# A change to a kernel

A Trainium2 kernel in raw Bass. Each change is traced through the code before it is run; then its result is given, and at the end why.

## The inputs

The reference program's inputs, by name, type and shape:

~~~text
x: float32 [32, 128, 128]
ctx_768: float32 [32, 128, 96]
mask_BxS2_bk0: bool [32, 128]
L0_attn_Wq: float32 [128, 128]
L0_attn_bq: float32 [128]
L0_attn_Wk: float32 [128, 128]
L0_attn_bk: float32 [128]
L0_attn_Wv: float32 [128, 128]
L0_attn_bv: float32 [128]
L0_attn_Wo: float32 [128, 128]
L0_attn_bo: float32 [128]
L0_xattn_Wq: float32 [128, 128]
L0_xattn_bq: float32 [128]
L0_xattn_Wk: float32 [96, 128]
L0_xattn_bk: float32 [128]
L0_xattn_Wv: float32 [96, 128]
L0_xattn_bv: float32 [128]
L0_xattn_Wo: float32 [128, 128]
L0_xattn_bo: float32 [128]
L0_ffn_router_w: float32 [128, 8]
L0_ffn_router_b: float32 [8]
L0_ffn_routed_w1: float32 [8, 128, 64]
L0_ffn_routed_w3: float32 [8, 128, 64]
L0_ffn_routed_w2: float32 [8, 64, 128]
L0_ffn_shared_w1: float32 [2, 128, 64]
L0_ffn_shared_w3: float32 [2, 128, 64]
L0_ffn_shared_w2: float32 [2, 64, 128]
L1_attn_W_attn: float32 [128, 384]
L1_attn_b_attn: float32 [384]
L1_attn_W_proj: float32 [128, 128]
L1_attn_b_proj: float32 [128]
L1_xattn_ln_x_g: float32 [96]
L1_xattn_ln_x_b: float32 [96]
L1_xattn_ln_l_g: float32 [128]
L1_xattn_ln_l_b: float32 [128]
L1_xattn_qn_g: float32 [64]
L1_xattn_kn_g: float32 [64]
L1_xattn_Wq: float32 [128, 128]
L1_xattn_Wkv: float32 [256, 96]
L1_xattn_Wlkv: float32 [256, 128]
L1_xattn_Wo: float32 [128, 128]
L1_xattn_bo: float32 [128]
L1_ffn_router_w: float32 [128, 8]
L1_ffn_router_b: float32 [8]
L1_ffn_w1: float32 [8, 128, 512]
L1_ffn_b1: float32 [8, 512]
L1_ffn_w2: float32 [8, 512, 128]
L1_ffn_b2: float32 [8, 128]
~~~

## The kernel

This version passes the check below. Parts that the changes do not touch are left out, as marked.

~~~python
from contextlib import ExitStack
import math
import numpy as np
import concourse.bass as bass
from concourse import mybir
F32, F32R, U8, I32 = mybir.dt.float32, mybir.dt.float32r, mybir.dt.uint8, mybir.dt.int32
ACT, ALU, AX = mybir.ActivationFunctionType, mybir.AluOpType, mybir.AxisListType
P = 128
B, D, DC = 32, 128, 96
H, DH = 16, 8
GB = 4
NG = B // GB
GT = GB * P
# ... lines 14 to 23 left out
TB = 2
TT = TB * P
MOST = B * P // TT
N_TILES = 2 * B * P // TT + E1 - 1
ROW = P + 2
BLANKS = 4
N_ROUTED = -(-((E1 - 1) * B * P + N_TILES * TT) // (P * BLANKS)) * P * BLANKS
NOWHERE = 1 << 20
AW = ["q", "q2", "k", "k2", "v", "o"]
ATT = {"self": 0, "cross": 1, "causal": 2}
N_WEIGHTS = 3 * len(AW) * P
COL_LATENT = 3 * 4
COL_V0 = COL_LATENT + 6
COL_RELU = COL_V0 + 1
# ... lines 38 to 45 left out
C_ID, C_ONES, C_MASK = 0, P, 5 * P
# ... lines 47 to 61 left out
C_TILE_ROW = C_TILE + N_TILES
C_HOME = C_TILE_ROW + N_TILES
N_CONST = C_HOME + 2 * B
PHASE_SEMS = 70
def phase_semaphores(nc, ctx, phase, kind):
    numbers = sorted(nc.free_semaphores)[-2 * PHASE_SEMS:]
    own, other = (numbers[i * PHASE_SEMS:(i + 1) * PHASE_SEMS] for i in (phase % 2, 1 - phase % 2))
    free = iter(own)
    def sem(name):
        return ctx.enter_context(nc.semaphore(f"{kind}_{name}", num=next(free)))
    return sem, range(other[0], other[-1] + 1)
# ... lines 73 to 78 left out
        block = ctx.enter_context(nc.Block())
        consts_in, weights_in, rows_in, x_in = sem("consts_in"), sem("weights_in"), sem("rows_in"), sem("x_in")
        split, ones_zero, blank_made = sem("weights_hi_done"), sem("ones_zero"), sem("blank_made")
        turned = sem("weights_turned")
        @block.sync
        def _(sp):
            def load_group(sp, G, done):
                sp.dma_start(sb["x"][:, G * GT:(G + 1) * GT].rearrange("p (b d) -> p b d", d=D),
                             x[G * GB:(G + 1) * GB].rearrange("b p d -> p b d")).then_inc(done, 16)
            sp.dma_start(staged[:, :], consts[:, 0:N_CONST_R]).then_inc(consts_in, 16)
            load_group(sp, 0, x_in)
            sp.dma_start(staged_w[:, :], weights).then_inc(weights_in, 16)
            load_group(sp, 1, x_in)
            for G in range(2, NG):
                load_group(sp, G, ready["x"])
            for name, tile, src in later:
                sp.dma_start(sb[tile][:, :], src).then_inc(ready[name], 16)
            sp.wait_ge(blank_made, 2)
            sp.dma_start(routed.rearrange("(p n r) c -> p n (r c)", p=P, r=BLANKS),
                         sb["blank"][:, :, :].rearrange("p r c -> p (r c)").unsqueeze(1)
                         .broadcast_to([P, N_ROUTED // (P * BLANKS), BLANKS * ROW])).then_inc(ready["blank"], 16)
            sp.wait_ge(x_in, 32)
        @block.gpsimd
        def _(pool):
            pool.memset(sb["head_ones"][:, :, :], 0.0).then_inc(ones_zero, 1)
            pool.memset(sb["blank"][:, :, :], 0.0).then_inc(blank_made, 1)
            pool.wait_ge(blank_made, 1)
            pool.memset(sb["blank"][:, :, P].bitcast(I32), NOWHERE).then_inc(blank_made, 1)
            for m in sb["maxes"]:
                pool.memset(m[:, :], 0.0)
            for v in sb["v"]:
                pool.memset(v[:, :, :, :], 0.0)
            pool.wait_ge(ones_zero, 1)
            for j in range(U):
                pool.memset(sb["head_ones"][:, j, DH * j:DH * (j + 1)], 1.0)
        @block.scalar
        def _(act):
            act.dma_start(sb["const"][:, :], consts[:, N_CONST_R:N_CONST]).then_inc(rows_in, 16)
            act.dma_start(sb["cols"][:, :], cols).then_inc(rows_in, 16)
            act.dma_start(sb["rows"][:, :], rows).then_inc(rows_in, 16)
            w_out = weights.rearrange("p (a n c) -> p a n c", n=len(AW), c=P)[:, :, AW.index("o"), :]
            act.dma_start(sb["w_out"][:, :].rearrange("p (a c) -> p a c", c=P), w_out).then_inc(rows_in, 16)
            act.wait_ge(consts_in, 16)
            act.activation(sb["const_r"][:, :], staged[:, :], ACT.Copy)
            act.activation(sb["ident"][:, :], staged[:, C_ID:C_ID + P], ACT.Copy)
# ... lines 124 to 144 left out
            dve.tensor_copy(sb["w_hi"][:, :], staged_w[:, :]).then_inc(split, 1)
            dve.tensor_copy(sb["rows_hi"][:, :], sb["rows"][:, 0:N_ROWS_R]).then_inc(split, 1)
            dve.wait_ge(split, 2)
            dve.tensor_tensor(sb["w_lo"][:, :], staged_w[:, :], sb["w_hi"][:, :].bitcast(F32), ALU.subtract)
# ... lines 149 to 175 left out
def attention(nc, phase, kinds, sb, bank, context=None, x_ready=None):
    NBT, NGT = len(kinds) * B, len(kinds) * NG
    scale = float(DH) ** -0.5
    KEY, QUERY = 0, 1
    def kind(n):
        return kinds[n // B]
    def of_group(G):
        return kinds[G // NG]
    def weight(G, name, rows=P):
# ... lines 185 to 199 left out
    def x_group(G, tile="x"):
        return sb[tile][:, G % NG * GT:(G % NG + 1) * GT]
    S, T = bank[:, 0:2 * GT], bank[:, 2 * GT:6 * GT]
    OM, PB = bank[:, 6 * GT:7 * GT], bank[:, 7 * GT:8 * GT]
# ... lines 204 to 227 left out
    PIECES = ("k", "k2", "q", "q2", "v")
    pb_uses = count("PE", ("y", "x", "c") + PIECES)
# ... lines 230 to 232 left out
    with ExitStack() as ctx:
        def buf(name, shape, dt=F32):
            return ctx.enter_context(nc.sbuf_tensor(f"{kinds[0]}_{name}", shape, dt))
        sem, used_before = phase_semaphores(nc, ctx, phase, kinds[0])
# ... lines 237 to 263 left out
        pb_read = sem("pb_read")
        max_done, clipped = sem("max_done"), sem("clipped")
        recip_done, heads_done, x_kept = sem("recip_done"), sem("heads_done"), sem("x_kept")
        power_done, var_done, rstd_made, rstd_done = (sem("power_done"), sem("var_done"), sem("rstd_made"),
# ... lines 268 to 274 stand in the diff
        def rows_of(u):
            return slice(32 * u, 32 * u + 32)
        def batch_cols(n):
            return slice((n % GB) * P, (n % GB + 1) * P)
# ... lines 279 to 281 left out
        def _(pe):
            def split_matmul(out, l, r):
                pe.matmul(out, l[0], r[0], start=True, stop=False)
                pe.matmul(out, l[0], r[1], start=False, stop=False)
                return pe.matmul(out, l[1], r[0], start=False, stop=True)
# ... lines 287 to 417 left out
        def _(act):
# ... lines 419 to 446 left out
            def layernorm(G):
# ... lines 448 to 450 left out
                for b in range(GB):
                    op = act.activation(xn[:, b, :], x_of(GB * G + b), ACT.Identity,
                                        scale=rstd[:, b:b + 1], bias=shift_ln[:, b:b + 1])
                op.then_inc(xn_done, 1)
            def round_inputs(G):
                act.wait_ge(x_transposed, G + 1)
                act.activation(x_hi[:, :], PB, ACT.Copy).then_inc(x_hi_done, 1)
            def round_context(G):
                act.wait_ge(c_transposed, G - G0 + 1)
                act.activation(c_hi[:, :], PB[0:DC, :], ACT.Copy).then_inc(c_hi_done, 1)
            for step, i in steps("ACT"):
# ... lines 462 to 467 left out
                elif step in ("kh", "qh"):
                    hi_of(i, "kq".index(step[0]))
                elif step == "xh":
                    round_inputs(i)
                elif step == "ch":
# ... lines 473 to 478 stand in the diff
                dve.wait_ge(scored, 2 * n + pair + 1)
# ... lines 480 to 482 left out
                dve.tensor_reduce(out.rearrange("p j u -> p u j"), S.rearrange("p (u j k) -> p u j k", u=2, j=U),
                                  AX.X, ALU.max, negate=True).then_inc(max_done, 1)
            def clip_scores(n, pair):
                dve.wait_ge(keyed, 2 * (n - B0) + pair + 1)
                t = T[:, 2 * pair * GT:(2 * pair + 2) * GT]
                dve.tensor_scalar(t, t, CLAMP / scale, -CLAMP / scale, ALU.min, ALU.max).then_inc(clipped, 1)
# ... lines 489 to 514 left out
            def moments(G):
                if of_group(G) == "self" and G >= 2:
                    dve.wait_ge(x_ready, 16 * (NG - 2))
                if G >= NG:
                    dve.wait_ge(pb_read, pb_uses["y", GB * (G - NG) + GB - 1])
# ... lines 520 to 528 left out
            def input_lo(G):
                dve.wait_ge(x_hi_done, G + 1)
                dve.tensor_tensor(x_lo[:, :], PB, x_hi[:, :].bitcast(F32), ALU.subtract).then_inc(pb_read, 1)
# ... lines 532 to 538 stand in the diff
                dve.wait_ge(lo_done, remainders[("kl", "ql")[i], G])
                c = 2 * (G % NG) + i
                dve.tensor_reduce(sb["lo_sums"][:, c:c + 1], kq_lo[i][G % 2][:, :].bitcast(F32),
                                  AX.X, ALU.add).then_inc(lo_summed, 1)
# ... lines 543 to 548 stand in the diff
                    clip_scores(i, int(step[1]))
# ... lines 550 to 570 left out
        def _(pool):
            def reciprocal_deviation(G):
# ... lines 573 to 582 left out
                pool.wait_ge(rstd_made, G + 1)
# ... lines 584 to 591 stand in the diff
                last = max(pb_uses["kq"[i], G], pb_uses[("k2", "q2")[i], G])
                pool.wait_ge(pb_read, last)
# ... lines 594 to 596 left out
                pool.tensor_tensor(full[i][:, :], by_cos[i][:, :, :].rearrange("p b t -> p (b t)"),
                                   by_sin[i][:, :, :].rearrange("p b t -> p (b t)"), ALU.add).then_inc(full_done, 1)
            def lo_of(G, i):
                pool.wait_ge(hi_done, rounded[("kh", "qh")[i], G])
                if G > 1:
                    pool.wait_ge(shifted, 2 * (GB * G - GB))
                    if of_group(G - 2) == "cross":
                        pool.wait_ge(lo_summed, sums[("ks", "qs")[i], G - 2])
                pool.tensor_tensor(kq_lo[i][G % 2][:, :], full[i][:, :], kq_hi[i][G % 2][:, :].bitcast(F32),
                                   ALU.subtract).then_inc(lo_done, 1)
# ... lines 607 to 628 left out
            pool.sem_clear(used_before)
            pool.memset(power[:, :], -0.5).then_inc(power_done, 1)
            pool.wait_ge(power_done, 1)
            for step, i in steps("POOL"):
# ... lines 633 to 640 left out
                elif step in ("kl", "ql"):
                    lo_of(i, "kq".index(step[0]))
                elif step == "rs":
# ... lines 644 to 732 stand in the diff
    H1, H3, GATE, YT, TR, LG = ps[0:2], ps[2:4], ps[4], ps[5], ps[6], ps[7]
    cr = sb["const_r"]
# ... lines 735 to 740 stand in the diff
        def buf(name, shape, dt=F32):
            return ctx.enter_context(nc.sbuf_tensor(f"ffn0_{name}", shape, dt))
        sem, used_before = phase_semaphores(nc, ctx, phase, "ffn0")
        raw = sb["raw_ffn0"]
        w_hi, w_lo = buf("w_hi", [P, WU + E0], F32R), buf("w_lo", [P, WU + E0], F32R)
# ... lines 746 to 758 left out
        g_parts = [buf(f"g_parts{i}", [2 * E0, GT], F32R) for i in range(2)]
        silu = [buf(f"silu{i}", [P, GT]) for i in range(2)]
        gate = [buf(f"gate{i}", [P, GT]) for i in range(2)]
# ... lines 762 to 767 stand in the diff
        y_summed, y_back = sem("y_summed"), sem("y_back")
        x_hi_done, x_lo_done, e_done, g_done = sem("x_hi_done"), sem("x_lo_done"), sem("e_done"), sem("g_done")
        silu_done, gate_copied, y_copied = sem("silu_done"), sem("gate_copied"), sem("y_copied")
        stats_done, mean_done, shift_done, xn_done = sem("stats_done"), sem("mean_done"), sem("shift_done"), sem("xn_done")
        routed, x_added = sem("routed"), sem("x_added")
        product_done, gated, shared_done = sem("product_done"), sem("gated"), sem("shared_done")
        constants, var_done, rstd_done, passed = sem("constants"), sem("var_done"), sem("rstd_done"), sem("passed")
# ... lines 775 to 789 stand in the diff
            return hidden[k % 2] if k < NB - 1 else hidden[2]
        @block.tensor
        def _(pe):
            def split_matmul(out, l, r, start=True, stop=True):
                pe.matmul(out, l[0], r[0], start=start, stop=False)
                pe.matmul(out, l[0], r[1], start=False, stop=False)
                return pe.matmul(out, l[1], r[0], start=False, stop=stop)
            def weight(c, width=P):
                return w_hi[:, c:c + width], w_lo[:, c:c + width]
            def xs(n, cols=slice(0, GT)):
                return x_hi[n % 2][:, cols], x_lo[n % 2][:, cols]
            def up(it, n, k):
# ... lines 802 to 807 stand in the diff
                if i - 1 > 0:
                    pe.wait_ge(product_done, it * (2 * NB) + (i - 1))
                split_matmul(H3[i % 2][:, :], weight((NB + k) * P), xs(n)).then_inc(h3_made, 1)
# ... lines 811 to 816 stand in the diff
                pe.matmul(GATE[:, :], sel, g_parts[n % 2][:, :], start=True, stop=True).then_inc(gate_spread, 1)
# ... lines 818 to 827 left out
            def transpose_x(it, n):
                pe.wait_ge(xn_done, it * 2 + (n + 1))
                if n - 2 > 0:
# ... lines 831 to 841 stand in the diff
                    mm = split_matmul(LG[:, b * E0:(b + 1) * E0], xs(n, slice(b * P, (b + 1) * P)), weight(WU, E0))
                mm.then_inc(logits_made, 1)
            def transpose_gates(it, n):
                pe.wait_ge(routed, it * (2 * RS) + (RS * (n + 1)))
                for b in range(GB):
                    mm = pe.transpose(LG[0:2 * E0, b * P:(b + 1) * P], gate_parts[:, b, :].bitcast(F32), sb["ident"][:, :])
                mm.then_inc(g_transposed, 1)
# ... lines 849 to 854 stand in the diff
                    mm = pe.transpose(TR[:, b * P:(b + 1) * P], y[:, b * P:(b + 1) * P], sb["ident"][:, :])
                mm.then_inc(y_back, 1)
            def slot(it, n):
                if there(it, n + 1) and not there(it, n):
                    transpose_x(it, n + 1)
                for k in range(NB):
                    if there(it, n):
                        up(it, n, k)
                        if k < NB - 1:
                            spread_gate(it, n, k)
                    if k == 0 and there(it, n) and there(it, n + 1):
                        transpose_x(it, n + 1)
                    if k >= 2 and there(it, n):
                        down(it, n, k - 2)
                    elif k < 2 and there(it, n - 1):
# ... lines 870 to 880 stand in the diff
            def copy(out, src, done):
                act.activation(out, src, ACT.Copy).then_inc(done, 1)
            def make_silu(it, n, k):
# ... lines 884 to 887 left out
                act.activation(silu[i % 2][:, :], H1[i % 2][:, :], ACT.Silu).then_inc(silu_done, 1)
# ... lines 889 to 894 left out
            def normalise(it, G):
# ... lines 896 to 898 left out
                for b in range(GB):
# ... lines 900 to 905 stand in the diff
                        input_hi(it, n + 1)
                    if there(it, n):
                        make_silu(it, n, k)
                        if k < NB - 1:
                            copy_gate(it, n, k)
                    if k == 0 and there(it, n) and there(it, n + 1):
                        input_hi(it, n + 1)
                    if k == 1 and there(it, n - 1):
                        act.wait_ge(y_summed, it * (2 * NB) + (NB * n))
# ... lines 915 to 920 stand in the diff
                        act.wait_ge(g_transposed, it * 2 + (n + 2))
                        if n - 1 >= 0:
                            act.wait_ge(gate_spread, it * (2 * NB - 2) + ((NB - 1) * n))
                        copy(g_parts[(n + 1) % 2][:, :], LG[0:2 * E0, :], g_done)
            def input_hi(it, n):
                act.wait_ge(x_transposed, it * 2 + (n + 1))
# ... lines 927 to 935 stand in the diff
            def make_product(it, n, k):
# ... lines 937 to 948 left out
                dve.tensor_tensor(out[:, :], silu[i % 2][:, :], H3[i % 2][:, :], ALU.mult).then_inc(product_done, 1)
            def by_expert(x):
                return x.unsqueeze(2).broadcast_to([P, GB, E0])
            def route(it, n, steps):
                base = RS * n
                for s in steps:
# ... lines 955 to 991 left out
                    elif s == 17:
                        op = dve.tensor_tensor(gates[:, :, :], shares[:, 0, :, :], shares[:, 1, :, :], ALU.add)
                    elif s == 18:
                        op = dve.tensor_copy(gate_parts[:, :, 0:E0], gates[:, :, :])
                    else:
# ... lines 997 to 1003 stand in the diff
                    dve.wait_ge(shift_done, it * 2 + G)
# ... lines 1005 to 1016 left out
            def input_lo(it, n):
# ... lines 1018 to 1023 stand in the diff
                        input_lo(it, n + 1)
                    if there(it, n):
                        make_product(it, n, k)
# ... lines 1027 to 1033 stand in the diff
                        route(it, n + 1, range(7, 13))
                    if k == 2 and there(it, n + 2):
                        shift(it, n + 2)
                    if k == 3 and there(it, n + 1):
                        route(it, n + 1, range(13, RS))
                    if k == NB - 1 and there(it, n - 1):
                        dve.wait_ge(y_back, it * 2 + n)
# ... lines 1041 to 1049 stand in the diff
            def gate_hidden(it, n, k):
# ... lines 1051 to 1069 left out
            def second_exp(it, n):
                pool.wait_ge(routed, it * (2 * RS) + (RS * n + 13))
# ... lines 1072 to 1086 stand in the diff
            run(pool, slot)
def relu_experts(nc, phase, sb, ps, w, routed, returned, out):
    X = sb["x"]
    HT, YT, TI, TO = ps[0:2], ps[2:4], ps[4], ps[5]
    tile_src, tile_w, tile_b = sb["tile_src"], sb["tile_w"], sb["tile_b"]
    NX, NY, NW = 8, 4, 4
    with ExitStack() as ctx:
        def buf(name, shape, dt=F32):
            return ctx.enter_context(nc.sbuf_tensor(f"relu_{name}", shape, dt))
        sem, used_before = phase_semaphores(nc, ctx, phase, "relu")
        w_tile = [buf(f"w_tile{i}", [P, 2 * F1]) for i in range(NW)]
        slots = [buf(f"slots{i}", [P, TB, ROW]) for i in range(NX)]
        back = [buf(f"back{k}", [P, B * D]) for k in range(2)]
# ... lines 1100 to 1106 left out
        s_done = sem("s_done")
# ... lines 1108 to 1116 stand in the diff
            def transpose_in(t):
# ... lines 1118 to 1162 left out
        def _(act):
            def rectify(t, c, r):
# ... lines 1165 to 1168 left out
                act.activation(hidden[i % C1][:, :], HT[i % 2][:, 0:TT], ACT.Relu,
                               bias=sb["cols"][:, bass.ds(r + (COL_RELU + c), 1)]).then_inc(hidden_done, 1)
            def add_bias(t, r):
# ... lines 1172 to 1174 left out
                act.activation(y_t[t % 2][:, :], YT[t % 2][:, 0:TT], ACT.Identity,
                               bias=sb["cols"][:, bass.ds(r + (COL_RELU + C1), 1)]).then_inc(y_t_done, 1)
            r_before = None
            for t in range(N_TILES):
                r = act.value_load(tile_b[0:1, t:t + 1], min_val=0, max_val=(E1 - 1) * (C1 + 1))
                for c in range(C1):
                    rectify(t, c, r)
                    if c == 1 and t > 0:
# ... lines 1183 to 1188 stand in the diff
                dve.wait_ge(transposed, t + 1)
# ... lines 1190 to 1192 left out
            def weigh(t):
                dve.wait_ge(y_back, t + 1)
                if t >= NY:
                    dve.wait_ge(y_sent[t % NY], 16 * TB * (t // NY))
# ... lines 1197 to 1205 left out
            weigh(N_TILES - 1)
# ... lines 1207 to 1213 stand in the diff
                        .then_inc(x_added, 1)
        @block.gpsimd
        def _(pool):
            def send(t):
                pool.wait_ge(y_done, t + 1)
                for b in range(TB):
                    pool.indirect_dma_start(
                        returned[:, :], bass.IndirectOffsetOnAxis(ap=slots[t % NX][:, b, P:P + 1].bitcast(I32), axis=0),
                        y[t % NY][:, b, :], None, bounds_check=2 * B * P - 1, oob_is_err=False).then_inc(y_sent[t % NY], 16)
            pool.sem_clear(used_before)
            for t in range(N_TILES):
                send(t)
        @block.sync
        def _(sp):
            for t in range(N_TILES):
                at = sp.value_load(tile_w[0:1, t:t + 1], min_val=0, max_val=(E1 - 1) * P)
                if t >= NW:
                    sp.wait_ge(y_summed, C1 * (t - NW + 1))
                sp.dma_start(w_tile[t % NW][:, :], w[bass.ds(at, P), :]).then_inc(w_in[t % NW], 16)
                row = sp.value_load(tile_src[0:1, t:t + 1], min_val=0, max_val=N_ROUTED - TT)
                if t >= NX:
                    before = t - NX
                    sp.wait_ge(y_sent[before % NY], 16 * TB * (before // NY + 1))
                sp.dma_start(slots[t % NX][:, :, :], routed[bass.ds(row, TT), :].rearrange("(b p) r -> p b r", p=P))\
# ... lines 1238 to 1252 stand in the diff
    X = sb["x"]
    TR, PL, PC, KT, S, T, O, M = ps
    cr, cols = sb["const_r"], sb["cols"]
    ident, ident_r = sb["ident"][:, :], cr[:, C_ID:C_ID + P]
# ... lines 1257 to 1262 left out
    PB = 2 * GB
# ... lines 1264 to 1299 left out
        def buf(name, shape, dt=F32):
            return ctx.enter_context(nc.sbuf_tensor(f"latent_{name}", shape, dt))
        sem, used_before = phase_semaphores(nc, ctx, phase, "latent")
        raw = sb["raw_xattn1"]
        w_hi, w_lo = buf("w_hi", [P, 5 * P], F32R), buf("w_lo", [P, 5 * P], F32R)
        wo = raw[:, 5 * P:6 * P]
# ... lines 1306 to 1333 left out
        rows = [buf(f"rows{i}", [P, 2, GB, ROW]) for i in range(4)]
# ... lines 1335 to 1340 left out
        base, ranked, chosen = buf("base", [P, E1]), buf("ranked", [P, PB, E1]), buf("chosen", [P, 2, PB, E1])
# ... lines 1342 to 1363 left out
        neg_max_done, x_added = sem("neg_max_done"), sem("x_added")
# ... lines 1365 to 1367 left out
        ctx_loaded, passed = sem("ctx_loaded"), sem("passed")
# ... lines 1369 to 1377 left out
        block = ctx.enter_context(nc.Block())
# ... lines 1379 to 1407 left out
            def split_matmul(out, l, r, start=True, stop=True):
                pe.matmul(out, l[0], r[0], start=start, stop=False)
                pe.matmul(out, l[0], r[1], start=False, stop=False)
                return pe.matmul(out, l[1], r[0], start=False, stop=stop)
# ... lines 1412 to 1847 left out
            for step, i in steps("DVE"):
# ... lines 1849 to 1928 left out
        def _(sp):
            for G in range(NG):
                if G > 0:
                    sp.wait_ge(c_normal, G)
                sp.dma_start(ctx_in[:, :, :], t["ctx_768"][G * GB:(G + 1) * GB, :, :].rearrange("b p d -> p b d"))\
                    .then_inc(ctx_loaded, 16)
            for i in range(4):
                sp.wait_ge(scattered[i], SENT * len(range(i, NG, 4)))
def decoder(nc, t, out):
    with ExitStack() as ctx:
        def buf(name, shape, dt=F32):
            return ctx.enter_context(nc.sbuf_tensor(name, shape, dt))
        def sem(name):
            return ctx.enter_context(nc.semaphore(name))
        sb = {
            "x": buf("x_all", [P, B * D]),
            "const_r": buf("const_r", [P, N_CONST_R], F32R),
            "ident": buf("ident", [P, P]),
            "const": buf("const", [P, N_CONST - N_CONST_R]),
            "cols": buf("cols", [P, N_COLS]),
# ... lines 1949 to 1955 left out
        bank = ctx.enter_context(nc.psum_tensor("bank", [P, 8 * GT], F32))[:, :]
        ps = [bank[:, i * GT:(i + 1) * GT] for i in range(8)]
        ready = {name: sem(f"{name}_weights_in") for name in ("x", "blank", "ffn0", "xattn1")}
        routed = nc.dram_tensor("routed", (N_ROUTED, ROW), F32, kind="Internal").ap()
        returned = nc.dram_tensor("returned", (2 * B * P, D), F32, kind="Internal").ap()
        sb["blank"] = buf("blank", [P, BLANKS, ROW])
        with ExitStack() as early:
            def buf(name, shape, dt=F32):
                return early.enter_context(nc.sbuf_tensor(name, shape, dt))
# ... lines 1965 to 1973 left out
            load_setup(nc, t["x"], t["weights"], t["cols"], t["rows"], t["consts"],
                       [("ffn0", "raw_ffn0", t["w_ffn0"]), ("xattn1", "raw_xattn1", t["w_xattn1"]),
                        ("xattn1", "mask_by_row", t["mask_by_row"]), ("xattn1", "mask_by_col", t["mask_by_col"])],
                       sb, sem, ready, routed)
            with ExitStack() as kept:
# ... lines 1979 to 1992 stand in the diff
    c[:, C_ID:C_ID + P] = eye
# ... lines 1994 to 2004 left out
    c[:, C_DESCEND:C_DESCEND + E1] = E1 - np.arange(E1)
    c[:, C_FILL:C_FILL + MOST] = TT * np.arange(MOST)
# ... lines 2007 to 2013 stand in the diff
    hidden = np.triu(np.ones((P, P), np.float32), 1) * np.float32(MASKED)
# ... lines 2015 to 2017 left out
        for part in range(parts):
# ... lines 2019 to 2037 left out
    rows_of = lambda v: np.broadcast_to(v, (P, len(v)))
    pad = lambda w: np.concatenate([w, np.zeros((P - len(w),) + w.shape[1:], w.dtype)])
    wq, wk, wv, wo = (i["L0_attn_" + n].T for n in ("Wq", "Wk", "Wv", "Wo"))
    bq, bk = i["L0_attn_bq"], i["L0_attn_bk"]
    w = [wq, wq[:, half], wk, wk[:, half], wv, wo]
    cols = [bq, bq[half], bk, bk[half]]
# ... lines 2044 to 2059 left out
    rows = bo + [xa["bo"]] + bv + [i["L0_ffn_router_b"], i["L1_ffn_router_b"]]
# ... lines 2061 to 2064 left out
    w_ffn1 = np.concatenate([i["L1_ffn_w1"], i["L1_ffn_w2"].reshape(E1, C1, P, D).transpose(0, 2, 1, 3).reshape(E1, P, F1)],
                            2).reshape(E1 * P, 2 * F1)
# ... lines 2067 to 2095 left out
~~~

## The check

Each version is built for the chip and then run in the instruction-level simulator with its race detector on. The run must end, and the outputs must be finite and agree with the reference within bounds. A version can fail by a data race, a semaphore race, a deadlock, NaN or inf, wrong values, a read of memory that it has not written, or a refusal by the build. The simulator fills memory that was never written with NaN and refuses most reads of bytes that still belong to an earlier tile.

## Change 1, to the kernel above

~~~diff
--- before.py
+++ after.py
@@ -268,7 +268,7 @@
                                                       sem("rstd_done"))
         full_done, lo_done, k_masked, q_masked = sem("full_done"), sem("lo_done"), sem("k_masked"), sem("q_masked")
         max_clipped, biased, lo_summed = sem("max_clipped"), sem("biased"), sem("lo_summed")
-        ctx_loaded = sem("ctx_loaded")
+        ctx_loaded, keys_summed, keys_rounded = sem("ctx_loaded"), sem("keys_summed"), sem("keys_rounded")
         block = ctx.enter_context(nc.Block())
         B0 = kinds.index("cross") * B if "cross" in kinds else NBT
         G0 = B0 // GB
@@ -473,6 +473,9 @@
                     round_context(i)
                 elif step == "ln":
                     layernorm(i)
+            if "cross" in kinds:
+                act.wait_ge(keys_summed, NG)
+                act.activation(sb["key_hi"][:, :], sb["key_sums"][:, :], ACT.Copy).then_inc(keys_rounded, 1)
         @block.vector
         def _(dve):
             def head_max(n, pair):
@@ -532,7 +535,7 @@
             def context_sums(G):
                 dve.wait_ge(c_hi_done, G - G0 + 1)
                 dve.tensor_reduce(sb["key_sums"][:, G % NG * GB:(G % NG + 1) * GB],
-                                  PB[0:DC, :].rearrange("p (b k) -> p b k", k=P), AX.X, ALU.add)
+                                  PB[0:DC, :].rearrange("p (b k) -> p b k", k=P), AX.X, ALU.add).then_inc(keys_summed, 1)
             def context_lo(G):
                 dve.tensor_tensor(c_lo[:, :], PB[0:DC, :], c_hi[:, :].bitcast(F32), ALU.subtract).then_inc(pb_read, 1)
             def sum_lo(G, i):
@@ -543,6 +546,8 @@
             def add_output(n):
                 dve.wait_ge(out_projected, n + 1)
                 dve.wait_ge(biased, n // GB + 1)
+                if kind(n) == "cross":
+                    dve.wait_ge(x_kept, 16 * (n // GB - G0 + 1))
                 dve.tensor_tensor(x_of(n), PB[:, 0:P], x_of(n), ALU.add).then_inc(pb_read, 1)
             for step, i in steps("DVE"):
                 if step in ("x0", "x1"):
@@ -584,8 +589,6 @@
                 pool.tensor_tensor(shift_ln[:, :], shift_ln[:, :], rstd[:, :], ALU.mult).then_inc(rstd_done, 1)
             def add_bias(G):
                 pool.wait_ge(xn_done, G + 1)
-                if of_group(G) == "cross":
-                    pool.wait_ge(x_kept, 16 * (G - G0 + 1))
                 x = x_group(G)
                 pool.tensor_tensor(x, x, rows(G, 0).unsqueeze(1).broadcast_to([P, GB, P]), ALU.add).then_inc(biased, 1)
             def turned(G, i):
@@ -644,89 +647,27 @@
                     reciprocal_deviation(i)
                 elif step == "bo":
                     add_bias(i)
+            if "cross" in kinds:
+                pool.wait_ge(keys_rounded, 1)
+                pool.tensor_tensor(sb["key_lo"][:, :], sb["key_sums"][:, :], sb["key_hi"][:, :].bitcast(F32), ALU.subtract)
+                pool.wait_ge(lo_summed, 2 * NG)
+                pool.tensor_scalar(sb["zeros"][:, :], sb["lo_sums"][:, :], 0.0, None, ALU.mult)
         if "cross" in kinds:
             @block.sync
             def _(sp):
                 for G in range(NG):
-                    if G0:
-                        sp.wait_ge(pb_read, pb_uses["y", B0 - B + GB * G + GB - 1])
-                    sp.dma_start(x_group(G, "x_before"), x_group(G)).then_inc(x_kept, 16)
                     if G > 0:
                         sp.wait_ge(c_transposed, G)
                     sp.dma_start(ctx_in[:, :, :], context[G * GB:(G + 1) * GB, :, :].rearrange("b p d -> p b d"))\
                         .then_inc(ctx_loaded, 16)
-def uniform_guard(nc, phase, sb, ps):
-    a = ATT["cross"]
-    wv, wo = (slice((a * len(AW) + AW.index(n)) * P, (a * len(AW) + AW.index(n) + 1) * P) for n in "vo")
-    with ExitStack() as ctx:
-        def buf(name, shape, dt=F32):
-            return ctx.enter_context(nc.sbuf_tensor(f"guard_{name}", shape, dt))
-        sem, used_before = phase_semaphores(nc, ctx, phase, "guard")
-        key_hi, key_lo = buf("key_hi", [DC, B], F32R), buf("key_lo", [DC, B], F32R)
-        zeros, bad, ones, flag = buf("zeros", [P, 2 * NG]), buf("bad", [P, 1]), buf("ones", [P, P]), ps[0][:, 256:257].bitcast(I32)
-        found = buf("found", [P, 1])
-        v_mean, v_hi, v_lo = buf("v_mean", [P, B]), buf("v_hi", [P, B], F32R), buf("v_lo", [P, B], F32R)
-        y = buf("y", [B, D])
-        steps, ones_set, means_made, mean_copied = sem("steps"), sem("ones_set"), sem("means_made"), sem("mean_copied")
-        y_made, y_spread, y_added = sem("y_made"), sem("y_spread"), sem("y_added")
-        block = ctx.enter_context(nc.Block())
-        @block.gpsimd
-        def _(pool):
-            pool.sem_clear(used_before)
-            pool.memset(ones[:, :], 1.0).then_inc(ones_set, 1)
-        @block.vector
-        def _(dve):
-            dve.tensor_copy(key_hi[:, :], sb["key_sums"][:, :]).then_inc(steps, 1)
-            dve.tensor_scalar(zeros[:, :], sb["lo_sums"][:, :], 0.0, None, ALU.mult).then_inc(steps, 1)
-            dve.wait_ge(steps, 2)
-            dve.tensor_tensor(key_lo[:, :], sb["key_sums"][:, :], key_hi[:, :].bitcast(F32), ALU.subtract)\
-                .then_inc(steps, 1)
-            dve.tensor_reduce(bad[:, :], zeros[:, :], AX.X, ALU.add).then_inc(steps, 1)
-            dve.wait_ge(means_made, 1)
-            dve.tensor_copy(found[:, :], ps[1][:, 0:1]).then_inc(steps, 1)
-            dve.wait_ge(mean_copied, 2)
-            dve.tensor_tensor(v_lo[:, :], v_mean[:, :], v_hi[:, :].bitcast(F32), ALU.subtract).then_inc(steps, 1)
-            dve.wait_ge(steps, 6)
-            dve.tensor_tensor(flag[:, :], found[:, :], found[:, :], ALU.not_equal).then_inc(steps, 1)
-            dve.wait_ge(y_made, 1)
-            dve.tensor_tensor(y[:, :], ps[2][0:B, 0:D], sb["rows"][0:B, a * P:(a + 1) * P], ALU.add)\
-                .then_inc(steps, 1)
-            for g in range(NG):
-                dve.wait_ge(y_spread, g + 1)
-                cols = slice(g * GT, (g + 1) * GT)
-                dve.tensor_tensor(sb["x_before"][:, cols], ps[1 + g % 7][:, :], sb["x_before"][:, cols], ALU.add)\
-                    .then_inc(y_added, 1)
-            dve.wait_ge(steps, 8)
-            dve.wait_ge(y_added, NG)
-            dve.copy_predicated(sb["x"][:, :], flag.broadcast_to([P, B * D]), sb["x_before"][:, :])
-        @block.tensor
-        def _(pe):
-            def split_matmul(out, l, r):
-                pe.matmul(out, l[0], r[0], start=True, stop=False)
-                pe.matmul(out, l[0], r[1], start=False, stop=False)
-                return pe.matmul(out, l[1], r[0], start=False, stop=True)
-            pe.wait_ge(ones_set, 1)
-            pe.wait_ge(steps, 4)
-            split_matmul(ps[0][:, 0:B], (sb["w_hi"][0:DC, wv], sb["w_lo"][0:DC, wv]), (key_hi[:, :], key_lo[:, :]))
-            pe.matmul(ps[1][:, 0:1], ones[:, :], bad[:, :], start=True, stop=True).then_inc(means_made, 1)
-            pe.wait_ge(steps, 6)
-            split_matmul(ps[2][0:B, 0:D], (v_hi[:, :], v_lo[:, :]), (sb["w_hi"][:, wo], sb["w_lo"][:, wo]))\
-                .then_inc(y_made, 1)
-            pe.wait_ge(steps, 8)
-            for b in range(B):
-                if b == 7 * GB:
-                    pe.wait_ge(y_added, 1)
-                mm = pe.matmul(ps[1 + (b // GB) % 7][:, (b % GB) * P:(b % GB + 1) * P],
-                               sb["ident"][0:B, b:b + 1].broadcast_to([B, P]), y[:, :], start=True, stop=True)
-                if b % GB == GB - 1:
-                    mm.then_inc(y_spread, 1)
-        @block.scalar
-        def _(act):
-            act.wait_ge(means_made, 1)
-            act.activation(v_mean[:, :], ps[0][:, 0:B], ACT.Identity, scale=1.0 / P,
-                           bias=sb["cols"][:, COL_V0:COL_V0 + 1]).then_inc(mean_copied, 1)
-            act.wait_ge(mean_copied, 1)
-            act.activation(v_hi[:, :], v_mean[:, :], ACT.Copy).then_inc(mean_copied, 1)
+                    if G > 0:
+                        sp.wait_ge(biased, G0 + G)
+                        if G > 1:
+                            sp.wait_ge(x_kept, 16 * (G - 1))
+                        sp.dma_start(x_group(G - 1, "x_before"), x_group(G - 1)).then_inc(x_kept, 16)
+                sp.wait_ge(biased, G0 + NG)
+                sp.wait_ge(x_kept, 16 * (NG - 1))
+                sp.dma_start(x_group(NG - 1, "x_before"), x_group(NG - 1)).then_inc(x_kept, 16)
 def gated_experts(nc, phase, sb, ps, ready):
     NB = E0 // 2 + 1
     X = sb["x"]
@@ -735,6 +676,9 @@
     table = lambda c, n: sb["const"][:, c - N_CONST_R:c - N_CONST_R + n]
     first_wins = table(C_DESCEND, E0).unsqueeze(1).broadcast_to([P, GB, E0])
     router_b = sb["rows"][:, R_ROUTER0:R_ROUTER0 + E0]
+    wv = (ATT["cross"] * len(AW) + AW.index("v")) * P
+    w_out = sb["w_out"][:, ATT["cross"] * P:(ATT["cross"] + 1) * P]
+    EARLY = [YT, GATE, H1[1], H3[1]]
     WU = 2 * NB * P
     NH = 3
     with ExitStack() as ctx:
@@ -762,6 +706,12 @@
         product = [buf(f"product{i}", [P, GT]) for i in range(2)]
         hidden = [buf(f"hidden{i}", [P, GT]) for i in range(NH)]
         y = buf("y", [P, GT])
+        v_mean, ones, flag = buf("v_mean", [P, B]), buf("ones", [P, P]), buf("flag", [P, 1], I32)
+        found, y_mean = buf("found", [P, 1]), [buf(f"y_mean{i}", [P, GT]) for i in range(2)]
+        ones_set, mean_made, mean_copied, bad_spread = (sem("ones_set"), sem("mean_made"), sem("mean_copied"),
+                                                        sem("bad_spread"))
+        flagged, y_spread, y_first, y_mean_read = sem("flagged"), sem("y_spread"), sem("y_first"), sem("y_mean_read")
+        y_added, chosen = sem("y_added"), sem("chosen")
         split, split_lo = sem("weights_hi_done"), sem("weights_lo_done")
         x_transposed, logits_made, g_transposed = sem("x_transposed"), sem("logits_made"), sem("g_transposed")
         h1_made, h3_made, gate_spread = sem("h1_made"), sem("h3_made"), sem("gate_spread")
@@ -775,15 +725,10 @@
         RS = 20
         block = ctx.enter_context(nc.Block())
         def run(engine, slot):
-            for n in range(-2, 2):
-                slot(0, n)
-            with engine.Fori(0, 2) as it:
-                for n in range(2, 4):
-                    slot(it, n)
-            for n in range(6, NG + 1):
+            for n in range(-2, NG + 1):
                 slot(0, n)
         def there(it, G):
-            return not isinstance(it, int) or 0 <= G < NG
+            return 0 <= G < NG
         def columns(it, G, b=0, width=GT):
             return X[:, bass.ds(it * (2 * GT) + G * GT + b * P, width)]
         def hidden_of(n, k):
@@ -802,6 +747,9 @@
                 i = NB * n + k
                 if k == 0:
                     pe.wait_ge(x_lo_done, it * 2 + (n + 1))
+                if i == 0:
+                    pe.wait_ge(y_mean_read, 2)
+                    pe.wait_ge(flagged, 1)
                 if i - 1 > 0:
                     pe.wait_ge(silu_done, it * (2 * NB) + (i - 1))
                 split_matmul(H1[i % 2][:, :], weight(k * P), xs(n)).then_inc(h1_made, 1)
@@ -811,6 +759,8 @@
             def spread_gate(it, n, k):
                 if k == 0:
                     pe.wait_ge(g_done, it * 2 + (n + 1))
+                if n == 0 and k == 0:
+                    pe.wait_ge(y_first, 2)
                 if (NB - 1) * n + k > 0:
                     pe.wait_ge(gate_copied, it * (2 * NB - 2) + ((NB - 1) * n + k))
                 sel = cr[0:2 * E0, C_PAIR + k * P:C_PAIR + (k + 1) * P]
@@ -831,11 +781,31 @@
                     pe.wait_ge(x_added, it * 2 + (n - 2))
                 if n > 0:
                     pe.wait_ge(x_lo_done, it * 2 + n)
+                if n - 2 >= 0:
+                    pe.wait_ge(y_mean_read, min(n + 1, NG - 2))
                 for b in range(GB):
                     mm = pe.transpose(TR[:, b * P:(b + 1) * P], xn[:, b, :], sb["ident"][:, :])
                 mm.then_inc(x_transposed, 1)
+            def mean_of_values():
+                pe.wait_ge(ones_set, 1)
+                pe.matmul(H3[0][:, 0:2 * NG], ones[:, :], sb["zeros"][:, :], start=True, stop=True).then_inc(bad_spread, 1)
+                split_matmul(H1[0][:, 0:B], (sb["w_hi"][0:DC, wv:wv + P], sb["w_lo"][0:DC, wv:wv + P]),
+                             (sb["key_hi"][:, :], sb["key_lo"][:, :])).then_inc(mean_made, 1)
+            def spread_mean(G):
+                if G == 0:
+                    pe.wait_ge(mean_copied, 1)
+                if G >= len(EARLY):
+                    pe.wait_ge(x_lo_done, G - 2)
+                out = EARLY[G] if G < len(EARLY) else TR
+                for b in range(GB):
+                    n = GB * G + b
+                    mm = pe.matmul(out[:, b * P:(b + 1) * P], v_mean[:, n:n + 1].broadcast_to([P, P]), w_out,
+                                   start=True, stop=True)
+                mm.then_inc(y_spread, 1)
             def make_logits(it, n):
                 pe.wait_ge(x_lo_done, it * 2 + (n + 1))
+                if n == 0:
+                    pe.wait_ge(split_lo, 1)
                 if n > 0:
                     pe.wait_ge(g_done, it * 2 + n)
                 for b in range(GB):
@@ -849,6 +819,7 @@
             def transpose_back(it, n):
                 pe.wait_ge(y_copied, it * 2 + (n + 1))
                 pe.wait_ge(x_lo_done, it * 2 + min(n + 3, NG))
+                pe.wait_ge(y_mean_read, min(n + 4, NG - 2))
                 if n > 0:
                     pe.wait_ge(x_added, it * 2 + n)
                 for b in range(GB):
@@ -870,11 +841,15 @@
                         down(it, n - 1, NB + k - 2)
                     if k == 1 and there(it, n + 1):
                         make_logits(it, n + 1)
+                    if k == 2 and n >= 0 and there(it, n + 4):
+                        spread_mean(n + 4)
                     if k == 3 and there(it, n - 1):
                         transpose_back(it, n - 1)
                     if k == NB - 1 and there(it, n + 1):
                         transpose_gates(it, n + 1)
-            pe.wait_ge(split_lo, 1)
+            mean_of_values()
+            for G in range(len(EARLY)):
+                spread_mean(G)
             run(pe, slot)
         @block.scalar
         def _(act):
@@ -900,6 +875,11 @@
                     op = act.activation(xn[:, b, :], columns(it, G, b, P), ACT.Identity, bias=shift_ln[:, b:b + 1],
                                         scale=rstd[:, b:b + 1])
                 op.then_inc(xn_done, 1)
+            def keep_mean(G):
+                act.wait_ge(y_spread, G + 1)
+                if G >= 4:
+                    act.wait_ge(y_added, G - 3)
+                copy(y_mean[G % 2][:, :], (EARLY[G] if G < len(EARLY) else TR)[:, :], y_mean_read)
             def slot(it, n):
                 for k in range(NB):
                     if k == 0 and not there(it, n) and there(it, n + 1):
@@ -915,6 +895,8 @@
                         if n - 1 > 0:
                             act.wait_ge(y_back, it * 2 + (n - 1))
                         copy(y[:, :], YT[:, :], y_copied)
+                    if k == 2 and n >= 0 and there(it, n + 4):
+                        keep_mean(n + 4)
                     if k == 3 and there(it, n + 2):
                         normalise(it, n + 2)
                     if k == NB - 1 and there(it, n + 1):
@@ -927,9 +909,14 @@
                 if n - 1 > 0:
                     act.wait_ge(h3_made, it * (2 * NB) + NB * (n - 1))
                 copy(x_hi[n % 2][:, :], TR[:, :], x_hi_done)
+            act.wait_ge(mean_made, 1)
+            act.activation(v_mean[:, :], H1[0][:, 0:B], ACT.Identity, scale=1.0 / P, bias=sb["cols"][:, COL_V0:COL_V0 + 1])\
+                .then_inc(mean_copied, 1)
             act.wait_ge(ready["ffn0"], 16)
             copy(w_hi[:, 0:WU], raw[:, 0:WU], split)
             copy(w_hi[:, WU:], raw[:, 3 * NB * P:], split)
+            keep_mean(2)
+            keep_mean(3)
             run(act, slot)
         @block.vector
         def _(dve):
@@ -997,7 +984,18 @@
                         op = dve.tensor_tensor(gate_parts[:, :, E0:2 * E0], gates[:, :, :],
                                                gate_parts[:, :, 0:E0].bitcast(F32), ALU.subtract)
                     op.then_inc(routed, 1)
+            def choose(G):
+                columns_of = slice(G * GT, (G + 1) * GT)
+                before = sb["x_before"][:, columns_of]
+                if G < 2:
+                    dve.wait_ge(y_spread, G + 1)
+                    dve.tensor_tensor(before, EARLY[G][:, :], before, ALU.add).then_inc(y_first, 1)
+                    dve.wait_ge(y_first, G + 1)
+                else:
+                    dve.wait_ge(y_added, G - 1)
+                dve.copy_predicated(X[:, columns_of], flag[:, :].broadcast_to([P, GT]), before).then_inc(chosen, 1)
             def moments(it, G):
+                dve.wait_ge(chosen, G + 1)
                 if G > 0:
                     dve.wait_ge(mean_done, it * (2 * GB) + (GB * G))
                     dve.wait_ge(rstd_done, it * 2 + G)
@@ -1018,6 +1016,11 @@
                 dve.wait_ge(x_hi_done, it * 2 + (n + 1))
                 dve.tensor_tensor(x_lo[n % 2][:, :], TR[:, :], x_hi[n % 2][:, :].bitcast(F32), ALU.subtract)\
                     .then_inc(x_lo_done, 1)
+            def split_weights():
+                dve.wait_ge(split, 2)
+                dve.tensor_tensor(w_lo[:, 0:WU], raw[:, 0:WU], w_hi[:, 0:WU].bitcast(F32), ALU.subtract)
+                dve.tensor_tensor(w_lo[:, WU:], raw[:, 3 * NB * P:], w_hi[:, WU:].bitcast(F32), ALU.subtract)\
+                    .then_inc(split_lo, 1)
             def slot(it, n):
                 for k in range(NB):
                     if k == 0 and not there(it, n) and there(it, n + 1):
@@ -1027,7 +1030,10 @@
                     if k == 0 and there(it, n) and there(it, n + 1):
                         input_lo(it, n + 1)
                     if k == 0 and there(it, n + 2):
+                        choose(n + 2)
                         moments(it, n + 2)
+                    if k == 0 and n == -2:
+                        split_weights()
                     if k == 1 and there(it, n + 1):
                         route(it, n + 1, range(0, 7))
                     if k == 2 and there(it, n + 1):
@@ -1041,9 +1047,11 @@
                         dve.wait_ge(xn_done, it * 2 + n)
                         x = columns(it, n - 1)
                         dve.tensor_tensor(x, TR[:, :], x, ALU.add).then_inc(x_added, 1)
-            dve.wait_ge(split, 2)
-            dve.tensor_tensor(w_lo[:, 0:WU], raw[:, 0:WU], w_hi[:, 0:WU].bitcast(F32), ALU.subtract)
-            dve.tensor_tensor(w_lo[:, WU:], raw[:, 3 * NB * P:], w_hi[:, WU:].bitcast(F32), ALU.subtract).then_inc(split_lo, 1)
+            dve.wait_ge(bad_spread, 1)
+            dve.tensor_reduce(found[:, :], H3[0][:, 0:2 * NG], AX.X, ALU.add).then_inc(flagged, 1)
+            dve.wait_ge(flagged, 1)
+            dve.tensor_tensor(flag[:, :], found[:, :], found[:, :], ALU.not_equal).then_inc(flagged, 1)
+            dve.wait_ge(flagged, 2)
             run(dve, slot)
         @block.gpsimd
         def _(pool):
@@ -1072,15 +1080,25 @@
                 if n > 0:
                     pool.wait_ge(e_done, it * 2 + n)
                 pool.tensor_tensor(e_second[:, :], euler[:, :], behind[:, :], ALU.pow).then_inc(e_done, 1)
+            def add_mean(G):
+                pool.wait_ge(y_mean_read, G - 1)
+                before = sb["x_before"][:, G * GT:(G + 1) * GT]
+                pool.tensor_tensor(before, before, y_mean[G % 2][:, :], ALU.add).then_inc(y_added, 1)
             def slot(it, n):
                 for k in range(NB):
+                    if k == 3 and n >= 0 and there(it, n + 4):
+                        add_mean(n + 4)
                     if k >= 1 and there(it, n):
                         gate_hidden(it, n, k - 1)
                     if k == 1 and there(it, n + 2):
                         reciprocal_deviation(it, n + 2)
                     if k == 2 and there(it, n + 1):
                         second_exp(it, n + 1)
+                    if k == 1 and n == -2:
+                        add_mean(2)
+                        add_mean(3)
             pool.sem_clear(used_before)
+            pool.memset(ones[:, :], 1.0).then_inc(ones_set, 1)
             pool.memset(power[:, :], -0.5).then_inc(constants, 1)
             pool.memset(euler[:, :], math.e).then_inc(constants, 1)
             pool.wait_ge(constants, 2)
@@ -1108,9 +1126,18 @@
         hidden_made, hidden_done = sem("hidden_made"), sem("hidden_done")
         y_summed, y_t_done, y_back, y_done = sem("y_summed"), sem("y_t_done"), sem("y_back"), sem("y_done")
         y_sent = [sem(f"y_sent{i}") for i in range(NY)]
-        back_in, x_added, stored = [sem(f"back_in{i}") for i in range(NG)], sem("x_added"), sem("stored")
+        back_in, x_added, stored = [sem(f"back_in{i}") for i in range(NG // 2)], sem("x_added"), sem("stored")
         def group(G):
             return X[:, G * GT:(G + 1) * GT]
+        def load_back(queue, k):
+            rows = returned[k * B * P:(k + 1) * B * P, :].rearrange("(p b) d -> p (b d)", p=P)
+            for H in range(NG // 2):
+                part = slice(2 * H * GT, 2 * (H + 1) * GT)
+                queue.dma_start(back[k][:, part], rows[:, part]).then_inc(back_in[H], 16)
+        def store(queue, G):
+            queue.wait_ge(x_added, 2 * (G + 1))
+            queue.dma_start(out[G * GB:(G + 1) * GB].rearrange("b p d -> p b d"),
+                            group(G).rearrange("p (b d) -> p b d", d=D)).then_inc(stored, 16)
         block = ctx.enter_context(nc.Block())
         @block.tensor
         def _(pe):
@@ -1183,6 +1210,11 @@
                         add_bias(t - 1, r_before)
                 r_before = r
             add_bias(N_TILES - 1, r_before)
+            for i in range(NY):
+                act.wait_ge(y_sent[i], 16 * TB * len(range(i, N_TILES, NY)))
+            load_back(act, 1)
+            for G in range(1, NG, 2):
+                store(act, G)
         @block.vector
         def _(dve):
             def keep_slots(t):
@@ -1207,7 +1239,7 @@
             for G in range(NG):
                 for k in range(2):
                     if k == 0:
-                        dve.wait_ge(back_in[G], 32)
+                        dve.wait_ge(back_in[G // 2], 32)
                     else:
                         dve.wait_ge(x_added, 2 * G + 1)
                     dve.tensor_tensor(group(G), group(G), back[k][:, G * GT:(G + 1) * GT], ALU.add)\
@@ -1238,15 +1270,9 @@
                     .then_inc(slots_in[t % NX], 16)
             for i in range(NY):
                 sp.wait_ge(y_sent[i], 16 * TB * len(range(i, N_TILES, NY)))
-            for G in range(NG):
-                for k in range(2):
-                    rows_of = slice(k * B * P + G * GT, k * B * P + (G + 1) * GT)
-                    sp.dma_start(back[k][:, G * GT:(G + 1) * GT].rearrange("p (b d) -> p b d", d=P),
-                                 returned[rows_of, :].rearrange("(b p) d -> p b d", p=P)).then_inc(back_in[G], 16)
-            for G in range(NG):
-                sp.wait_ge(x_added, 2 * (G + 1))
-                sp.dma_start(out[G * GB:(G + 1) * GB].rearrange("b p d -> p b d"),
-                             group(G).rearrange("p (b d) -> p b d", d=D)).then_inc(stored, 16)
+            load_back(sp, 0)
+            for G in range(0, NG, 2):
+                store(sp, G)
             sp.wait_ge(stored, 16 * NG)
 def latent_attention(nc, phase, sb, ps, t, ready, routed):
     kc, HL, DL = DC, 2, D // 2
@@ -1979,14 +2005,16 @@
                 sb["x_before"] = kept.enter_context(nc.sbuf_tensor("x_before", [P, B * D], F32))
                 sb["key_sums"] = kept.enter_context(nc.sbuf_tensor("key_sums", [DC, B], F32))
                 sb["lo_sums"] = kept.enter_context(nc.sbuf_tensor("lo_sums", [P, 2 * NG], F32))
+                sb["zeros"] = kept.enter_context(nc.sbuf_tensor("zeros", [P, 2 * NG], F32))
+                for part in ("key_hi", "key_lo"):
+                    sb[part] = kept.enter_context(nc.sbuf_tensor(part, [DC, B], F32R))
                 attention(nc, 0, ("self", "cross"), sb, bank, t["ctx_768"], ready["x"])
-                uniform_guard(nc, 1, sb, ps)
-            gated_experts(nc, 2, sb, ps, ready)
-            attention(nc, 3, ("causal",), sb, bank)
+                gated_experts(nc, 1, sb, ps, ready)
+            attention(nc, 2, ("causal",), sb, bank)
         for name in ("tile_src", "tile_w", "tile_b"):
             sb[name] = ctx.enter_context(nc.sbuf_tensor(name, [P, N_TILES], I32))
-        latent_attention(nc, 4, sb, ps, t, ready, routed)
-        relu_experts(nc, 5, sb, ps, t["w_ffn1"], routed, returned, out)
+        latent_attention(nc, 3, sb, ps, t, ready, routed)
+        relu_experts(nc, 4, sb, ps, t["w_ffn1"], routed, returned, out)
 def shape_constants():
     c = np.zeros((P, N_CONST), np.float32)
     eye = np.eye(P, dtype=np.float32)
@@ -2007,7 +2035,7 @@
     c[:, C_REGION:C_REGION + E1] = B * P * np.arange(E1)
     c[:, C_TILE:C_TILE + N_TILES] = np.arange(N_TILES)
     c[:, C_TILE_ROW:C_TILE_ROW + N_TILES] = TT * np.arange(N_TILES) - B * P
-    c[:, C_HOME:C_HOME + 2 * B] = P * np.arange(2 * B)[None, :] + np.arange(P)[:, None]
+    c[:, C_HOME:C_HOME + 2 * B] = (P * B * np.arange(2)[:, None] + np.arange(B)[None, :]).reshape(1, -1) + B * np.arange(P)[:, None]
     for k in range(E0 // 2):
         c[[2 * k, E0 + 2 * k], C_PAIR + k * P:C_PAIR + k * P + P // 2] = 1.0
         c[[2 * k + 1, E0 + 2 * k + 1], C_PAIR + k * P + P // 2:C_PAIR + (k + 1) * P] = 1.0
~~~

### Trace

1. Hunks in diff order.
 - `attention` gains `keys_summed` and `keys_rounded`.
 - ACT gets a tail that writes `key_hi`.
 - `context_sums` gains an increment.
 - `add_output` takes over the `x_kept` wait from `add_bias`.
 - POOL gets a tail that writes `key_lo` and `zeros`.
 - SP saves `x_before` after the bias, one group late.
 - `uniform_guard` goes.
 - `gated_experts` is unrolled over n = -2..8. It gains `mean_of_values`, `spread_mean`, `keep_mean`, `add_mean`, `choose`, `split_weights` and ten semaphores, and uses banks YT, GATE, H1, H3 and TR for the mean.
 - `relu_experts` loads `back` from two queues with four `back_in` semaphores and stores from two queues.
 - `decoder` renumbers phases and allocates `zeros`, `key_hi`, `key_lo`.
 - `C_HOME` changes.

2. Does `add_output` overwrite x before it is saved? For cross group g, SP issues the save after `wait_ge(biased, G0 + g + 1)`, and DVE waits `x_kept` 16*(g+1). Before save g, SP waits `x_kept` 16*g, so only one save is in flight and no later DMA can fill the count. Save 7 follows the loop and DVE waits 128 for it. The removed `pb_read` wait is covered: `biased` follows `xn_done`, and `moments` at G >= NG waits for the self output of that group.

3. Can SP's order deadlock? At G = 3 it waits `c_transposed` 3, loads context 3, waits `biased` G0+3 (cross group 2), then saves group 2. Context 4 therefore waits for the bias of group 2, which needs only `xn_done` of group 2. A cycle would need the step order to place the context transpose of group g+2 before group g's bias. The `steps` list is left out; nothing printed shows that.

4. Tails. `keys_summed` reaches 8 from eight `context_sums`; ACT then rounds, and POOL follows on `keys_rounded`. `sum_lo` gives two increments per cross group, 16 = 2*NG, so `zeros` reads complete `lo_sums`. Nothing in the steps waits on a tail. All three new tiles are written before the next block reads them, and `key_lo` is an F32R subtract on POOL like `kq_lo`, all SBUF.

5. Unrolling. The old ranges were -2..1, then 2..3 with it = 0,1 (groups 2..5), then 6..8. With it = 0 every count is in plain n, and `there` becomes 0 <= G < 8, true for the groups that the loop assumed. The count formulas already served n >= 6 with it = 0.

6. First PE work: `ones_set`, then H3[0] from `ones` and `zeros`, then H1[0] from `w_hi`/`key_hi`. ACT reads H1[0] into `v_mean` (`mean_copied` 1). PE spreads groups 0..3 into YT, GATE, H1[1], H3[1]. Each spread is four start=True matmuls on disjoint columns with no accumulation; by the Trainium skill's PSUM page the flag clears bits and not data, so earlier columns survive.
 Are these banks reused too soon? `up` at i == 0 waits `y_mean_read` 2 (H1[1] and H3[1] read by ACT) and `flagged` 1 (H3[0] read by DVE); H1[0] is closed by `mean_copied`. `spread_gate` at n = 0, k = 0 waits `y_first` 2, which frees GATE and YT, and `down` comes later on PE at k = 2.

7. TR in the steady state. In slot n PE does `transpose_x(n+1)` at k = 0, `spread_mean(n+4)` at k = 2, `transpose_back(n-1)` at k = 3.
 - Slot 0: `spread_mean(4)` waits `x_lo_done` 2, so groups 0 and 1 are out of TR.
 - Slot 1: `transpose_x(2)` waits `y_mean_read` min(3,6) = 3; groups 2, 3, 4 make 3. `spread_mean(5)` waits `x_lo_done` 3. `transpose_back(0)` waits 4, which is group 5.
 - Slot 2: `transpose_x(3)` waits `x_added` 1, closing the back transpose of slot 1 before `spread_mean(6)`.
 - Slot 3: `transpose_x(4)` waits `x_added` 2 and `y_mean_read` 5; `spread_mean(7)` is last and `transpose_back(2)` waits 6.
 - Slot 4: both waits cap at 6, the total.
 `x_lo_done` comes after `x_hi_done`, so no ACT read of TR is left. Two engines in one bank would be a collision by that PSUM page; these waits keep them apart.

8. `y_mean` has two slots. `keep_mean(4)` waits `y_added` 1 (group 2 added), `keep_mean(7)` waits 4 (group 5). `add_mean(G)` waits `y_mean_read` G-1: 1 for G = 2, 6 for G = 7. `choose(2)` waits `y_added` 1, `choose(7)` waits 6. Every count matches.

9. Does anything circle? DVE `choose(n+2)` in slot n needs POOL's add from slot n-2 (or from slot -2 for groups 2 and 3). ACT `keep_mean(n+4)` at k = 2 follows its silu and gate copy of k = 2, and PE's k = 2 work before the spread needs only silu i-1, product i-1 and a hidden from k = 1. In slot -2 DVE does `choose(0)` on `y_spread` 1, then `moments(0)`, then `split_weights` on `split` 2, which ACT raises before `run`. POOL's `reciprocal_deviation(0)` needs only `moments(0)`. PE's `make_logits` at n == 0 waits `split_lo`, ahead of `up` on the same queue. No cycle appears.

10. Same-engine dependencies. The Trainium skill's Vector page says a DVE read-after-write needs a wait. `found` to `flag` waits `flagged` 1, `flag` to use waits 2, the sum to `copy_predicated` waits `y_first` G+1, and `copy_predicated` to `moments` waits `chosen` G+1. All are present. `flag` is now I32 in SBUF with a stride-0 read; mask, data and output all start at partition 0.

11. Values. Saved x now contains the output bias, so dropping the row bias from y is consistent. `v_mean` broadcast times `w_out` gives the same row on all partitions. `w_out` is loaded from raw weight "o" under `rows_in`; the causal phase still needs the early tiles, and the mean is used before it.

12. Does the home row match the reload? `C_HOME` at column k*32+b, partition p is k*4096 + 32p + b. `load_back` views rows as "(p b) d", row 32p + b of half k. Equal, maximum 8191 within bounds. Each `back_in[H]` gets 16 from SP and 16 from ACT; `wait_ge(back_in[G // 2], 32)` is the full total. Both queues wait all `y_sent` first. Stores: even on SP, odd on ACT, `stored` totals 128, which SP awaits.

13. Space and semaphores. `x_before` (16 KiB) now lives beside the expert phase, plus about 5 KiB new; that total and the 70-semaphore count rest on left-out lines. Phases 0..4 still alternate parity, so `used_before` clears the other set.

14. No fault is found. The riskiest access is the mean's use of TR between transposes, closed by `pe.wait_ge(y_mean_read, min(n + 4, NG - 2))` and its companions. Remaining doubt is the hidden step order behind SP's `biased` wait and the space total. The forecast is a pass.

Verdict before the run: it passes the check (chance of passing: 79 in 100).

### Result

The version passed the check.

## Why change 1 passed

A near version failed with a semaphore race:

~~~text
SemaphoreRace: Activation (I-9580) increments semaphore 192:ffn0_y_mean_read from 1 to 2 and is not ordered after DVE (I-9931)'s wait for it >= 1, which can be met by DVE (I-9929) (incremented it to 1) and also by this update: on hardware the wait may pass after either.
~~~

From that version to this one (the hunks that bear on the fault; one other is left out):

~~~diff
--- before.py
+++ after.py
@@ -711,6 +711,6 @@
         ones_set, mean_made, mean_copied, bad_spread = (sem("ones_set"), sem("mean_made"), sem("mean_copied"),
                                                         sem("bad_spread"))
-        flagged, y_spread, y_mean_read, y_added, chosen = (sem("flagged"), sem("y_spread"), sem("y_mean_read"),
-                                                           sem("y_added"), sem("chosen"))
+        flagged, y_spread, y_first, y_mean_read = sem("flagged"), sem("y_spread"), sem("y_first"), sem("y_mean_read")
+        y_added, chosen = sem("y_added"), sem("chosen")
         split, split_lo = sem("weights_hi_done"), sem("weights_lo_done")
         x_transposed, logits_made, g_transposed = sem("x_transposed"), sem("logits_made"), sem("g_transposed")
@@ -749,5 +749,5 @@
                     pe.wait_ge(x_lo_done, it * 2 + (n + 1))
                 if i == 0:
-                    pe.wait_ge(y_mean_read, 4)
+                    pe.wait_ge(y_mean_read, 2)
                     pe.wait_ge(flagged, 1)
                 if i - 1 > 0:
@@ -761,5 +761,5 @@
                     pe.wait_ge(g_done, it * 2 + (n + 1))
                 if n == 0 and k == 0:
-                    pe.wait_ge(y_mean_read, 4)
+                    pe.wait_ge(y_first, 2)
                 if (NB - 1) * n + k > 0:
                     pe.wait_ge(gate_copied, it * (2 * NB - 2) + ((NB - 1) * n + k))
@@ -783,5 +783,5 @@
                     pe.wait_ge(x_lo_done, it * 2 + n)
                 if n - 2 >= 0:
-                    pe.wait_ge(y_mean_read, min(n + 3, NG))
+                    pe.wait_ge(y_mean_read, min(n + 1, NG - 2))
                 for b in range(GB):
                     mm = pe.transpose(TR[:, b * P:(b + 1) * P], xn[:, b, :], sb["ident"][:, :])
@@ -820,5 +820,5 @@
                 pe.wait_ge(y_copied, it * 2 + (n + 1))
                 pe.wait_ge(x_lo_done, it * 2 + min(n + 3, NG))
-                pe.wait_ge(y_mean_read, min(n + 6, NG))
+                pe.wait_ge(y_mean_read, min(n + 4, NG - 2))
                 if n > 0:
                     pe.wait_ge(x_added, it * 2 + n)
@@ -990,6 +990,6 @@
                 if G < 2:
                     dve.wait_ge(y_spread, G + 1)
-                    dve.tensor_tensor(before, EARLY[G][:, :], before, ALU.add).then_inc(y_mean_read, 1)
-                    dve.wait_ge(y_mean_read, G + 1)
+                    dve.tensor_tensor(before, EARLY[G][:, :], before, ALU.add).then_inc(y_first, 1)
+                    dve.wait_ge(y_first, G + 1)
                 else:
                     dve.wait_ge(y_added, G - 1)
@@ -1082,5 +1082,5 @@
                 pool.tensor_tensor(e_second[:, :], euler[:, :], behind[:, :], ALU.pow).then_inc(e_done, 1)
             def add_mean(G):
-                pool.wait_ge(y_mean_read, G + 1)
+                pool.wait_ge(y_mean_read, G - 1)
                 before = sb["x_before"][:, G * GT:(G + 1) * GT]
                 pool.tensor_tensor(before, before, y_mean[G % 2][:, :], ALU.add).then_inc(y_added, 1)
~~~

The tightest place is `choose` for groups 0 and 1. DVE adds the mean into `before`, then `copy_predicated` reads those bytes. The Trainium skill's Vector page says that DVE program order alone does not make such a read safe, so `dve.wait_ge(y_first, G + 1)` must mean that DVE's own add is complete. It does: only that add increments `y_first`, so value 1 means group 0 and value 2 means group 1.

The near version put this increment on `y_mean_read`, which ACT also raises in `keep_mean`. The message names a DVE wait for >= 1 that either the DVE update or the ACT update can meet. The pair is likely `choose(0)`'s wait and the copy of `keep_mean(2)`. Group 0 needs `y_spread` 1 and `keep_mean(2)` needs `y_spread` 3; nothing orders DVE's add before ACT's copy. The copy could therefore have released `copy_predicated` before the add landed (not run on a chip).

The rule, from the message: a wait must not be meetable by an increment that is ordered neither after it nor after the increments that it counts. With ACT alone on `y_mean_read`, its counts drop by two, as in `add_mean`'s `G - 1`, and `up` and `spread_gate` wait 2 on `y_mean_read` and `y_first` respectively.

The trace in hindsight. Steps 6, 7, 8 and 10 decided it: the `y_mean_read` counts 2, 3, 4, 5 and 6 recount correctly, and step 10 cites `y_first` G+1. No step checked that each of these semaphores has one incrementing engine, which is what the near version's message turned on. Step 9 is false in "needs only silu i-1, product i-1 and a hidden from k=1": `spread_gate` at k = 2 also waits `gate_copied` at (NB - 1) * n + 2. ACT's copies through k = 1 meet that, so no cycle follows. Step 3 left the step order open, step 13 the space and semaphore totals; the pass settles these for the build and simulator. Step 9 on `reciprocal_deviation` also rested on left-out lines.

To carry over. When several engines signal progress on related buffers, list which engine increments each semaphore as well as its totals; a small wait guarding an engine's own earlier write must not be one that an unordered engine's increment can meet in place of that write's own.
